# A change to a kernel

A Trainium2 kernel in raw Bass. Each change is traced through the code before it is run; then its result is given, and at the end why.

## The inputs

From the reference program:

~~~python
kernel_name = 'mk_adaln_d1_jaxref_r8_7783b9'
~~~

The reference program's inputs, by name, type and shape:

~~~text
L0_attn_x: float32 [4, 1024, 128]
L0_attn_Wqkv: float32 [128, 384]
L0_attn_Wproj: float32 [128, 128]
L0_attn_bproj: float32 [128]
L0_attn_alpha: float32 [16]
L0_attn_beta: float32 [16]
L0_attn_gamma: float32 [16]
L0_attn_A: float32 [4, 16, 16]
L0_attn_Wphi1: float32 [4, 16, 8]
L0_attn_bphi1: float32 [4, 8]
L0_attn_Wphi2: float32 [4, 8, 2]
L0_attn_bphi2: float32 [4, 2]
L0_attn_Wpsi1: float32 [4, 16, 16]
L0_attn_bpsi1: float32 [4, 16]
L0_attn_ln_g: float32 [4, 16]
L0_attn_ln_b: float32 [4, 16]
L0_attn_Wpsi2: float32 [4, 16, 2]
L0_attn_bpsi2: float32 [4, 2]
L0_attn_mixing: float32 [4]
L0_attn_temp_scale: float32 []
L0_ffn_W_in: float32 [128, 128]
L0_ffn_b_in: float32 [128]
L0_ffn_W_gate: float32 [128, 8]
L0_ffn_b_gate: float32 [8]
L0_ffn_W1: float32 [8, 128, 512]
L0_ffn_b1: float32 [8, 512]
L0_ffn_W2: float32 [8, 512, 128]
L0_ffn_b2: float32 [8, 128]
L0_ffn_W_out: float32 [128, 128]
L0_ffn_b_out: float32 [128]
L0_c: float32 [4, 128]
L0_wmod: float32 [128, 768]
~~~

## The kernel

This version passes the check below. Parts that the changes do not touch are left out, as marked.

~~~python
from contextlib import ExitStack
import concourse.bass as bass
from concourse import mybir
F32 = mybir.dt.float32
F32R = mybir.dt.float32r
ACT = mybir.ActivationFunctionType
ALU = mybir.AluOpType
X = mybir.AxisListType.X
P = 128
B, N, C = 4, 1024, 128
H, HD = 16, 8
T = 4
KI, KH, KO = 16, 8, 2
E, DM = 8, 512
NT = N // P
GH = 4
NG = H // GH
NI = B * NG
PARTS = 3 * HD
ROWS = PARTS + 2
HALF = 512
CH = DM // P
# ... lines 23 to 25 left out
UNITS = 16
# ... lines 27 to 34 left out
    back = [next(d for d in range(1, STEPS) if order[(s - d) % STEPS] == order[s]) for s in range(STEPS)]
    return order, back
# ... lines 37 to 43 stand in the diff
    def did(self, ins):
        ins.then_inc(self.sem, 1)
        self.n += 1
    def value(self):
        return self.n if self.base is None else self.base + self.n
    def wait(self):
        self.eng.wait_ge(self.sem, self.value())
    def link(self, ins):
        self.did(ins)
        self.wait()
    def enter(self, index, per):
        self.outer = (self.base, self.n)
        start = self.n if self.base is None else self.base + self.n
        self.base, self.n, self.per = index * per + start, 0, per
    def leave(self, times):
        assert self.n == self.per, (self.n, self.per)
        base, n = self.outer
        self.base, self.n = base, n + times * self.per
def build(nc, a, out):
    with ExitStack() as ctx:
        def sb(name, shape, dt=F32):
            return ctx.enter_context(nc.sbuf_tensor(name, shape, dt))
        sems = {}
        def sig(name):
            if name not in sems:
                sems[name] = ctx.enter_context(nc.semaphore(name))
            return sems[name]
        ps = ctx.enter_context(nc.psum_tensor("ps", [P, 8, HALF], F32))
        q_dram = nc.dram_tensor("q_dram", [B * H, ROWS, N], F32)
# ... lines 73 to 78 stand in the diff
        wmod = sb("wmod", [P, 6 * C]); cmod = sb("cmod", [B, C])
        b1rows = sb("b1rows", [E * CH, P]); b2 = sb("b2", [E, C])
        bproj_bc = sb("bproj_bc", [P, C]); bout_bc = sb("bout_bc", [P, C])
        bin_col = sb("bin_col", [P, 1]); bgate_bc = sb("bgate_bc", [P, E])
# ... lines 83 to 86 left out
        MB = B * H
        bphi2_bc = sb("bphi2_bc", [MB, HD]); bpsi1_bc = sb("bpsi1_bc", [MB, T * KI])
        lng_bc = sb("lng_bc", [MB, T * KI]); lnb_bc = sb("lnb_bc", [MB, T * KI])
# ... lines 90 to 102 stand in the diff
        xn = sb("xn", [P, NT, C]); hT = sb("hT", [P, N])
        hsum = sb("hsum", [P, 2 * B]); hmean = sb("hmean", [P, B])
        qk_hi = sb("qk_hi", [P, 2, N], F32R); qk_lo = sb("qk_lo", [P, 2, N], F32R)
        qkm = sb("qkm", [B, 2, C]); qk = sb("qk", [MB, KI]); qkT = sb("qkT", [KI, MB])
# ... lines 107 to 110 left out
        Q = [sb(f"Q{i}", [P, N], F32R) for i in range(2)]
        K = [sb(f"K{i}", [P, GH, N], F32R) for i in range(2)]
        V = [sb(f"V{i}", [P, NT, GH, 32]) for i in range(2)]
# ... lines 114 to 136 stand in the diff
            return (2, 3, 7)[B_BANK[s]]
        def a_bank(s, ffn):
            return s % 2 if ffn else (0, 1, 5)[A_BANK[s]]
        def tiles(i):
            return ps[:, i, :].rearrange("p (t c) -> p t c", c=P)
# ... lines 142 to 145 left out
        row = lambda v, n: v.partition_broadcast(n)
# ... lines 147 to 177 left out
        def _(sp):
            def load_group(it, p):
                for j in range(GH):
                    head = it * GH + j
# ... lines 182 to 189 stand in the diff
                    sp.dma_start(Q[p][PARTS + part:P:32, HALF * half:HALF * (half + 1)].rearrange(
                        "j (t n) -> j t n", n=P).bitcast(F32), mrows[16 * part:16 * part + 16, :]).then_inc(sig("max_rows"), 16)
            def store_heads(it, half):
                sp.wait_ge(sig("o_moved"), it * 2 + half + 2)
# ... lines 194 to 219 stand in the diff
            for dst, src in loads[:2]:
                sp.dma_start(dst, src).then_inc(sig("mod_loaded"), 16)
            for b in range(B):
                sp.dma_start(x_all[:, b * NT:(b + 1) * NT, :], a["L0_attn_x"][b].rearrange("(t p) c -> p t c", p=P)).then_inc(sig(f"x_loaded{b}"), 16)
# ... lines 224 to 232 stand in the diff
            load_expert(0, 0)
            with sp.Fori(0, B) as b:
                for r in range(2):
                    dram = (q_dram, k_dram)[r][:, :, :].rearrange("(b h) r n -> b h r n", h=H)[b]
                    sp.wait_ge(sig("lo_ready"), b * 4 + 3 + r + 1)
                    for part, src in enumerate(((qk_hi, qk_hi, qk_lo), (qk_hi, qk_lo, qk_hi))[r]):
                        sp.dma_start(dram[:, HD * part:HD * (part + 1), :], src[:, r, :].bitcast(F32)).then_inc(sig("qk_stored"), 16)
# ... lines 240 to 244 left out
            sp.wait_ge(sig("qk_stored"), B * 6 * 16 + 1)
            sp.wait_ge(sig("qk_zero"), 4)
            sp.wait_ge(sig("rows_stored"), 64)
            load_group(0, 0)
            sp.wait_ge(sig("fac_ready"), 1)
            sp.dma_start(fac_dram[:, :], fac[:, :]).then_inc(sig("fac_stored"), 16)
            sp.wait_ge(sig("fac_stored"), 16)
# ... lines 252 to 272 stand in the diff
            sp.wait_ge(sig("w_loaded0"), 32 * (NI + 1))
            sp.wait_ge(sig("qk_loaded"), 128 * (NI + 1))
            sp.wait_ge(sig("max_rows"), 32 * (2 * NI + 1))
        @block.tensor
        def _(pe):
            mm = nc.tensor.matmul
            def a_back(s, ffn):
                return 2 if ffn else A_BACK[s]
            def score_max(a_i, to, p):
                nt, mh, j = a_i // 8, a_i // 4 % 2, a_i % 4
                mm(bank(to), Q[p][:, P * nt:P * (nt + 1)], K[p][:, j, HALF * mh:HALF * (mh + 1)],
                   start=True, stop=True).then_inc(sig("max_scores"), 1)
# ... lines 285 to 305 stand in the diff
                    pe.wait_ge(sig("exps"), it * STEPS + 4 * (v + 1) + CREDIT["exps"])
                    if v == 0:
                        pe.wait_ge(sig("v_staged"), it + 1)
                    if mt == 0:
                        pe.wait_ge(sig("o_moved"), it * 2 + half + 1)
                    for j in range(GH):
                        m = mm(ps[32 * j:32 * j + 32, 4, :], V[p][:, mt, j, :], probs[:, 4 * (mt % 2) + j, :],
                               start=(mt == 0), stop=(mt == NT - 1), tile_position=(0, 32 * j))
                    m.then_inc(sig("pv_done"), 1)
                for s in range(STEPS):
                    if s == LAG:
                        pe.wait_ge(sig("qk_loaded"), it * 128 + 256)
                    pe.wait_ge(sig("maxed"), it * STEPS + AHEAD + s + 1 - a_back(s, ffn))
                    score_max((s - LAG) % STEPS, a_bank(s, ffn), p if s < LAG else 1 - p)
                    half, mt, j = s // 32, s % 32 // 4, s % 4
                    if s % 32 == 0:
                        pe.wait_ge(sig("max_rows"), it * 64 + 32 * half + 32)
                    pe.wait_ge(sig("exps"), it * STEPS + s + 1 - B_BACK[s] + CREDIT["exps"])
                    if s == TURN[0] + 4:
                        pe.wait_ge(sig("max_moved"), it * 2 + 2)
                    if s == TURN[1] + 4:
                        pe.wait_ge(sig("max_moved"), it * 2 + 3)
# ... lines 328 to 334 stand in the diff
                        expert_down(s // 4 - 1, fi)
                    if s in TURN:
                        last = max(i for i in range(s) if B_BANK[i] == 2)
                        pe.wait_ge(sig("exps"), it * STEPS + last + 1 + CREDIT["exps"])
                        move_max(it * 2 + 1 + TURN.index(s), None)
                if ffn:
                    expert_down(UNITS - 1, fi)
                pv(2 * NT - 1)
            def post(b):
                pe.wait_ge(sig("o_normed"), b + 1)
                for t in range(NT):
                    m = mm(ps[:, 4 + t // 4, P * (t % 4):P * (t % 4 + 1)], oc[:, P * t:P * (t + 1)], wproj_g[:, b, :], start=True, stop=True)
                    if t % 4 == 3:
                        m.then_inc(sig("proj_done"), 1)
                for t in range(NT):
                    pe.wait_ge(sig("h2_normed"), b * NT + t + 1)
# ... lines 351 to 353 left out
                for f in range(2):
                    pe.wait_ge(sig("h2_modded"), b * 2 + f + 1)
# ... lines 356 to 381 stand in the diff
                pe.wait_ge(sig("y_ready"), b * 2 + 2)
            pe.wait_ge(sig("ident"), 2)
            pe.wait_ge(sig("mod_loaded"), 32)
            nc.tensor.transpose(ps[:, 0, 0:B], cmod[:, :], ident[0:B, 0:B]).then_inc(sig("c_turned"), 1)
# ... lines 386 to 392 left out
            pe.wait_ge(sig("loaded"), 16 * len(loads[2:]))
            nc.tensor.transpose(ps[:, 4, 0:E * CH], b1rows[:, :], ident[0:E * CH, 0:E * CH]).then_inc(sig("b1_turned"), 1)
            pe.wait_ge(sig("b1_ready"), 1)
            with pe.Fori(0, B) as b:
                for t in range(NT):
                    pe.wait_ge(sig("x_normed"), b * NT + t + 1)
                    m = nc.tensor.transpose(ps[:, t // 4, P * (t % 4):P * (t % 4 + 1)], xn[:, t, :], ident[:, :])
                    if t % 4 == 3:
                        m.then_inc(sig("x_turned"), 1)
                pe.wait_ge(sig("lo_ready"), b * 4 + 1)
                pe.wait_ge(sig("v_kept"), b * 2 + 1)
                for f in range(2):
                    pe.wait_ge(sig("h_ready"), b * 2 + f + 1)
                    for r in range(2):
                        mm(bank(2 + 2 * r + f), wqkv[:, C * r:C * (r + 1)], hT[:, HALF * f:HALF * (f + 1)], start=True, stop=True).then_inc(sig("qk_done"), 1)
# ... lines 408 to 418 left out
            nc.tensor.transpose(ps[0:KI, 1, 0:MB], qk[:, :], ident[0:MB, 0:MB]).then_inc(sig("ka_pe"), 1)
            pe.wait_ge(sig("ka_sb"), 1)
            mm(ps[0:T * KI, 0, 0:MB], ka_a[:, :, :].rearrange("d t e -> d (t e)"), qkT[:, :], start=True, stop=True).then_inc(sig("ka_pe"), 1)
            pe.wait_ge(sig("lo_ready"), 4 * B + 1)
            mm(ps[0:T * KH, 2, 0:MB], ka_phi1[:, :, :].rearrange("d t e -> d (t e)"), qkT[:, :], start=True, stop=True).then_inc(sig("ka_pe"), 1)
            pe.wait_ge(sig("blocks_loaded"), 16 * len(blocks))
            pe.wait_ge(sig("ka_sb"), 2)
            mm(ps[0:MB, 3, 0:T * KI], axT[:, :], ka_psi1[:, :], start=True, stop=True).then_inc(sig("ka_pe"), 1)
            pe.wait_ge(sig("ka_phi"), 1)
            mm(ps[0:MB, 4, 0:HD], phiT[:, :], ka_phi2[:, :], start=True, stop=True).then_inc(sig("ka_pe"), 1)
            pe.wait_ge(sig("ka_gelu"), 1)
            nc.tensor.transpose(ps[0:T * KI, 5, 0:MB], psi[:, :, :].rearrange("m t g -> m (t g)"), ident[0:MB, 0:MB]).then_inc(sig("ka_pe"), 1)
            pe.wait_ge(sig("v_kept"), 2 * B + 1)
            pe.wait_ge(sig("ka_sb"), 3)
            mm(ps[0:MB, 6, 0:HD], psiT[:, :], ka_psi2[:, :], start=True, stop=True).then_inc(sig("ka_pe"), 1)
# ... lines 434 to 444 left out
            with pe.Fori(1, B) as b:
                with pe.Fori(0, NG // 2) as gp:
                    for p in range(2):
                        main(b * NG + gp * 2 + p, p, True, b * NG + gp * 2 + p - NG)
                finish(b - 1)
                post(b)
# ... lines 451 to 471 stand in the diff
                        act.wait_ge(sig("pv_done"), it * 16 + s // 4 + 1)
# ... lines 473 to 479 stand in the diff
                act.wait_ge(sig("h2_turned"), b * 2 + 2)
                for f in range(2):
# ... lines 482 to 501 stand in the diff
            act.wait_ge(sig("var1"), B * NT)
            act_fn(std[:, :], mv[:, :, 1], ACT.Sqrt, bias=eps_col[:, 0:1]).then_inc(sig("std1"), 1)
            act.wait_ge(sig("b1_ready"), 1)
            with act.Fori(0, B) as b:
                for f in range(2):
                    act.wait_ge(sig("x_turned"), b * 2 + f + 2)
                    act_fn(hT[:, HALF * f:HALF * (f + 1)], bank(f), ACT.Identity, scale=mod_col[:, 1, bass.ds(b, 1)], bias=mod_col[:, 0, bass.ds(b, 1)],
                           accum_out=hsum[:, bass.ds(b * 2 + f, 1)]).then_inc(sig("h_ready"), 1)
                act.wait_ge(sig("qk_stored"), b * 96 + 1)
                for f in range(2):
                    for r in range(2):
                        act.wait_ge(sig("qk_done"), b * 4 + 2 * f + r + 1)
                        act_fn(qk_hi[:, r, HALF * f:HALF * (f + 1)], bank(2 + 2 * r + f), ACT.Identity, scale=qk_scale[:, r:r + 1]).then_inc(sig("hi_ready"), 1)
                for f in range(2):
                    act.wait_ge(sig("v_done"), b * 2 + f + 1)
                    act_fn(v_all[:, bass.ds(b * NG, NG), 4 * f:4 * f + 4, :].rearrange("p g t c -> p t g c"), bank(6 + f).rearrange("p (t g c) -> p t g c", t=4, g=NG), ACT.Copy).then_inc(sig("v_kept"), 1)
            act.wait_ge(sig("means_done"), 1)
            for r in range(2):
                act_fn(qkm[:, r, :], ps[0:B, 0, C * r:C * (r + 1)], ACT.Copy).then_inc(sig("means_ready"), 1)
            act.wait_ge(sig("ka_pe"), 3)
            act_fn(phiT[:, :], ps[0:T * KH, 2, 0:MB], ACT.Silu, bias=ka_bphi1[:, 0:1]).then_inc(sig("ka_phi"), 1)
            act.wait_ge(sig("ka_var"), 1)
            act_fn(pst[:, :], psv[:, :], ACT.Sqrt, bias=eps_col[0:MB, 0:1], scale=1.0 / KI).then_inc(sig("ka_std"), 1)
            act.wait_ge(sig("ka_psi"), 1)
            act_fn(psi[:, :, :], psq[:, :, :], ACT.Gelu).then_inc(sig("ka_gelu"), 1)
            with act.Fori(0, NG // 2) as gp:
                for p in range(2):
                    main(gp * 2 + p, p, False, None)
            post(0)
            with act.Fori(1, B) as b:
# ... lines 532 to 544 stand in the diff
            tt, tsc, stt = nc.vector.tensor_tensor, nc.vector.tensor_scalar, nc.vector.scalar_tensor_tensor
            red = nc.vector.tensor_reduce
            def take_max(a_i, at, count):
                nt, mh, j = a_i // 8, a_i // 4 % 2, a_i % 4
                dve.wait_ge(sig("max_scores"), count + 1)
                red(mxp[:, nt, mh, j:j + 1], bank(at), X, ALU.max).then_inc(sig("maxed"), 1)
            def split_max(half, done, p, k, staged):
# ... lines 552 to 562 left out
                tt(mparts[:, 1, :], mrow[:, :], mparts[:, 0, :].bitcast(F32), ALU.subtract).then_inc(sig("max_parts"), 1)
            def move_max(count, stored):
                dve.wait_ge(sig("max_turned"), count + 1)
# ... lines 566 to 582 stand in the diff
                    dve.wait_ge(sig(f"o_stored{half}"), it * 64 + 1)
                    nc.vector.tensor_copy(oT[:, half, :], bank(4)).then_inc(sig("o_moved"), 1)
                for s in range(STEPS):
                    take_max((s - LAG) % STEPS, a_bank(s, ffn), it * STEPS + AHEAD + s)
                    if s == LAG - 1:
                        split_max(1, it * STEPS + AHEAD + s + 1, p, it * 2 + 1, it + 1)
                    if s == LAG + 31:
                        split_max(0, it * STEPS + AHEAD + s + 1, 1 - p, it * 2 + 2, it + 2)
                    if s == 22:
                        move_max(it * 2 + 1, it * 64 + 32)
                    if s == 54:
# ... lines 594 to 603 stand in the diff
                ch.link(nc.vector.reciprocal(den[:, :], den[:, :]))
                dve.wait_ge(sig("fac_loaded"), 16 * B)
                stt(oc[:, :], oc[:, :], vfac[:, bass.ds(b, 1)], den[:, :], ALU.mult, ALU.mult).then_inc(sig("o_normed"), 1)
                dve.wait_ge(sig("xg_ready"), b + 1)
                dve.wait_ge(sig("y_ready"), b * 2)
                for f in range(2):
                    dve.wait_ge(sig("proj_done"), b * 2 + f + 1)
                    ch.did(tt(x1[:, 4 * f:4 * f + 4, :], tiles(4 + f), xg[:, 4 * f:4 * f + 4, :], ALU.add))
                ch.wait()
# ... lines 613 to 619 stand in the diff
                dve.wait_ge(sig("std2"), b + 1)
                ch.link(nc.vector.reciprocal(sd2[:, :], sd2[:, :]))
# ... lines 622 to 627 stand in the diff
                tt(lg[:, :, :], lg[:, :, :], over_experts(gm), ALU.subtract).then_inc(sig("logits_shifted"), 1)
                dve.wait_ge(sig("logit_exps"), b + 1)
                ch.link(red(gm[:, :], pr[:, :, :], X, ALU.add))
                ch.link(nc.vector.reciprocal(gm[:, :], gm[:, :]))
                ch.link(tt(pr[:, :, :], pr[:, :, :], over_experts(gm), ALU.mult))
                for src, pick in ((pr, g1), (g0, g2)):
# ... lines 634 to 637 left out
                    ch.link(tt(pick[:, :, :], pick[:, :, :], over_experts(gm), ALU.is_equal))
                    if pick is g1:
                        ch.link(stt(g0[:, :, :], g1[:, :, :], -2.0, pr[:, :, :], ALU.mult, ALU.add))
                ch.link(tt(g1[:, :, :], g1[:, :, :], g2[:, :, :], ALU.add))
# ... lines 642 to 648 stand in the diff
                dve.wait_ge(sig("stored"), b * 16 + 1)
                dve.wait_ge(sig("x1b_ready"), b + 1)
                for f in range(2):
                    dve.wait_ge(sig("wout_done"), b * 2 + f + 2)
                    tt(y[:, 4 * f:4 * f + 4, :], tiles(5 + f), x1[:, 4 * f:4 * f + 4, :], ALU.add).then_inc(sig("y_ready"), 1)
            nc.vector.memset(eps_col[:, :], EPS).then_inc(sig("eps_set"), 1)
            for i in range(E):
# ... lines 656 to 662 stand in the diff
            for i in range(2):
# ... lines 664 to 687 left out
            dve.wait_ge(sig("loaded"), 16 * len(loads[2:]))
# ... lines 689 to 700 left out
            nc.vector.tensor_copy(b1T[:, :], ps[:, 4, 0:E * CH]).then_inc(sig("b1_ready"), 1)
            with dve.Fori(0, B) as b:
                dve.wait_ge(sig("x_turned"), b * 2 + 1)
                for t in range(NT):
                    i = b * NT + t
                    tsc(xn[:, t, :], x_all[:, i, :], mv[:, bass.ds(i, 1), 0], rstd[:, bass.ds(i, 1)], ALU.subtract, ALU.mult).then_inc(sig("x_normed"), 1)
# ... lines 707 to 728 left out
            red(psv[:, :], psq[:, :, :], X, ALU.add).then_inc(sig("ka_var"), 1)
# ... lines 730 to 733 left out
            tt(psq[:, :, :], psq[:, :, :], grp(lnb_bc), ALU.add).then_inc(sig("ka_psi"), 1)
# ... lines 735 to 743 left out
            tsc(fac[:, :], fac[:, :], 1.0, gamma_col[:, 0:1], ALU.add, ALU.mult).then_inc(sig("fac_ready"), 1)
# ... lines 745 to 756 left out
            with dve.Fori(1, B) as b:
                ch.enter(b - 1, NG * PER + POST)
                with dve.Fori(0, NG // 2) as gp:
                    inner = Chain(dve, ch.sem)
                    inner.base, inner.n = ch.base + gp * (2 * PER), 0
                    keep, ch = ch, inner
# ... lines 763 to 765 left out
                    ch = keep
                ch.n += NG * PER
                finish(b - 1)
                post(b)
# ... lines 770 to 803 stand in the diff
                for t in range(NT):
                    m = nc.gpsimd.tensor_tensor(x1[:, t, :], x1[:, t, :], bout_g[:, b, :], ALU.add)
                m.then_inc(sig("x1b_ready"), 1)
            nc.gpsimd.memset(ident[:, :], 0.0).then_inc(sig("ident"), 1)
            for w in (ka_phi2, ka_psi1, ka_psi2):
                nc.gpsimd.memset(w[:, :], 0.0).then_inc(sig("blocks_zero"), 1)
            pool.wait_ge(sig("ident"), 1)
            nc.gpsimd.affine_select(out=ident[:, :], in_=ident[:, :], compare_op=ALU.not_equal, fill=1.0,
                                    base=0, pattern=[[-1, P]], channel_multiplier=1).then_inc(sig("ident"), 1)
            pool.wait_ge(sig("v_ones"), 2)
            pool.wait_ge(sig("loaded"), 16 * len(loads[2:]))
            pool.wait_ge(sig("b1_ready"), 1)
# ... lines 816 to 821 stand in the diff
                    main(gp * 2 + p, p, False, 0, gp * 2 + p)
# ... lines 823 to 839 stand in the diff
    from concourse import mybir as _mybir
# ... lines 841 to 851 left out
~~~

## The check

Each version is built for the chip and then run in the instruction-level simulator with its race detector on. The run must end, and the outputs must be finite and agree with the reference within bounds. A version can fail by a data race, a semaphore race, a deadlock, NaN or inf, wrong values, a read of memory that it has not written, or a refusal by the build. The simulator fills memory that was never written with NaN and refuses most reads of bytes that still belong to an earlier tile.

## Change 1, to the kernel above

~~~diff
--- before.py
+++ after.py
@@ -37,7 +37,7 @@
 TURN = (20, 52)
 B_BANK, B_BACK = rotation([s + i for s in TURN for i in range(4)])
 A_BANK, A_BACK = rotation(())
-CREDIT = {"exps": 8, "w2_done": 2, "pv_done": 2, "o_moved": 1, "relus": 1, "moe_added": 1, "x_turned": 1, "lo_ready": 1, "v_kept": 1, "qk_stored": 1, "wout_done": 1, "stored": 1, "o_stored0": 1, "o_stored1": 1}
+CREDIT = {"exps": 8, "w2_done": 2, "pv_done": 2, "o_moved": 1, "relus": 1, "w_split1": 1, "moe_taken": 1, "moe_added": 2, "x_turned": 1, "lo_ready": 1, "v_kept": 1, "qk_stored": 1, "wout_done": 1, "stored": 1, "o_stored0": 1, "o_stored1": 1}
 class Chain:
     def __init__(self, eng, sem):
         self.eng, self.sem, self.n, self.base = eng, sem, 0, None
@@ -73,6 +73,7 @@
         k_dram = nc.dram_tensor("k_dram", [B * H, ROWS, N], F32)
         o_dram = nc.dram_tensor("o_dram", [B * H, 2 * HD, N], F32)
         mean_dram = nc.dram_tensor("mean_dram", [2, B, C], F32)
+        route_dram = nc.dram_tensor("route_dram", [E, N], F32)
         fac_dram = nc.dram_tensor("fac_dram", [B * H, HD], F32)
         wqkv = sb("wqkv", [P, 3 * C]); wproj = sb("wproj", [P, C])
         win = sb("win", [P, C]); wout = sb("wout", [P, C]); wgate = sb("wgate", [P, E])
@@ -90,13 +91,14 @@
         bpsi2_bc = sb("bpsi2_bc", [MB, HD]); mix_bc = sb("mix_bc", [MB, T])
         temp_bc = sb("temp_bc", [MB, 1]); gamma_col = sb("gamma_col", [MB, 1])
         ident = sb("ident", [P, P]); rev = sb("rev", [P, E])
-        siluT = sb("siluT", [P, B]); silu_bc = sb("silu_bc", [P, B, P])
+        siluT = sb("siluT", [P, B])
         mod_col = sb("mod_col", [P, 4, B])
         gate_bc = sb("gate_bc", [P, 2, B * C])
         wproj_g = sb("wproj_g", [P, B, C]); wout_g = sb("wout_g", [P, B, C])
         bproj_g = sb("bproj_g", [P, B, C]); bout_g = sb("bout_g", [P, B, C])
         b1T = sb("b1T", [P, E * CH])
-        eps_col = sb("eps_col", [P, 1]); qk_scale = sb("qk_scale", [P, 2]); credit = sb("credit", [P, 16])
+        eps_col = sb("eps_col", [P, 1]); qk_scale = sb("qk_scale", [P, 2]); credit = sb("credit", [P, len(CREDIT) + 1])
+        pool_wait = sb("pool_wait", [P, 1])
         x_all = sb("x_all", [P, B * NT, C]); v_all = sb("v_all", [P, NI, NT, GH * HD])
         stats = sb("stats", [P, B * NT, 6]); mv = sb("mv", [P, B * NT, 2])
         std = sb("std", [P, B * NT]); rstd = sb("rstd", [P, B * NT])
@@ -114,23 +116,28 @@
         beta_g = [sb(f"beta_g{i}", [P, GH]) for i in range(2)]
         probs = sb("probs", [P, 8, HALF])
         gt0, gt1 = probs[:, 0:2, :], probs[:, 2:4, :]
+        silu_bc = probs[:, 4, :].rearrange("p (b n) -> p b n", b=B)
         mxp = sb("mxp", [P, NT, 2, GH]); mx = sb("mx", [P, 16]); mxb = sb("mxb", [P, 16])
         mrow = sb("mrow", [P, 16]); mparts = sb("mparts", [P, 2, 16], F32R)
         mrows = sb("mrows", [32, P])
         oT = sb("oT", [P, 2, HALF])
-        w1 = [sb(f"w1_{i}", [P, DM]) for i in range(2)]
-        w2 = [sb(f"w2_{i}", [P, CH, C]) for i in range(2)]
+        w_raw = [sb(f"w_raw{i}", [P, DM + CH * C]) for i in range(2)]
+        w_hi, w_lo = qk_hi, qk_lo
         b1s = [sb(f"b1s{i}", [P, 2, CH]) for i in range(2)]
-        rts = [sb(f"rts{i}", [P, 2, NT]) for i in range(2)]
-        mid = sb("mid", [P, 2, HALF])
+        mid_hi = sb("mid_hi", [P, 2, HALF], F32R); mid_lo = sb("mid_lo", [P, 2, HALF], F32R)
+        x_space = x_all[:, :, :].rearrange("p t c -> p (t c)")
+        route_bc = [x_space[:, N * i:N * (i + 1)] for i in range(2)]
+        weighted = x_space[:, 2 * N:3 * N].rearrange("p (i n) -> p i n", i=2)
+        mid = x_space[:, 3 * N:4 * N].rearrange("p (i n) -> p i n", i=2)
         oc = sb("oc", [P, N]); den = sb("den", [P, N])
         xg = sb("xg", [P, NT, C]); x1 = sb("x1", [P, NT, C])
         st2 = sb("st2", [P, NT, 6]); mv2 = sb("mv2", [P, NT, 2]); sd2 = sb("sd2", [P, NT])
-        tT = sb("tT", [P, N])
+        t_raw = oc
+        t_hi = sb("t_hi", [P, N], F32R); t_lo = sb("t_lo", [P, N], F32R)
         lg = sb("lg", [P, NT, E]); pr = sb("pr", [P, NT, E]); g0 = sb("g0", [P, NT, E])
         g1 = sb("g1", [P, NT, E]); g2 = sb("g2", [P, NT, E]); gm = sb("gm", [P, NT])
         route = sb("route", [P, NT, E]); routeT = sb("routeT", [E, N])
-        acc = sb("acc", [P, NT, C]); accT = sb("accT", [P, N]); y = sb("y", [P, NT, C])
+        accT = sb("accT", [P, N]); y = sb("y", [P, NT, C])
         def bank(i):
             return ps[:, i, :]
         def b_bank(s):
@@ -182,8 +189,16 @@
                     sp.dma_start(Q[p][32 * j:32 * j + ROWS, :].bitcast(F32), q_dram[head]).then_inc(sig("qk_loaded"), 16)
                     sp.dma_start(K[p][32 * j:32 * j + ROWS, j, :].bitcast(F32), k_dram[head]).then_inc(sig("qk_loaded"), 16)
             def load_expert(e, u):
-                sp.dma_start(w1[u][:, :], a["L0_ffn_W1"][e]).then_inc(sig(f"w_loaded{u}"), 16)
-                sp.dma_start(w2[u][:, :, :], a["L0_ffn_W2"][e].rearrange("(c p) d -> p c d", p=P)).then_inc(sig(f"w_loaded{u}"), 16)
+                sp.dma_start(w_raw[u][:, 0:DM], a["L0_ffn_W1"][e]).then_inc(sig(f"w_loaded{u}"), 16)
+                sp.dma_start(w_raw[u][:, DM:].rearrange("p (c d) -> p c d", d=C), a["L0_ffn_W2"][e].rearrange("(c p) d -> p c d", p=P)).then_inc(sig(f"w_loaded{u}"), 16)
+            def load_routes(g, fi, batches):
+                sp.wait_ge(sig("route_stored"), batches * 16)
+                sp.wait_ge(sig("moe_taken"), fi * 4 + 1)
+                for u in range(2):
+                    sp.dma_start(route_bc[u], row(route_dram[g * 2 + u], P)).then_inc(sig("route_loaded"), 16)
+            def load_residual(b):
+                sp.wait_ge(sig("h2_normed"), b * NT)
+                sp.dma_start(xg[:, :, :], a["L0_attn_x"][b].rearrange("(t p) c -> p t c", p=P)).then_inc(sig("xg_loaded"), 16)
             def max_rows(count, p, half):
                 sp.wait_ge(sig("max_moved"), count + 1)
                 for part in range(2):
@@ -194,26 +209,28 @@
                 for j in range(GH):
                     sp.dma_start(o_dram[it * GH + j, :, HALF * half:HALF * (half + 1)],
                                  oT[32 * j:32 * j + 2 * HD, half, :]).then_inc(sig(f"o_stored{half}"), 16)
-            def main(it, p, ffn, g, fi):
+            def main(it, p, ffn, g, fi, b=None):
                 sp.wait_ge(sig("exps"), it * STEPS + CREDIT["exps"])
                 load_group((it + 1) % NI, 1 - p)
                 if ffn:
-                    sp.wait_ge(sig("w2_done"), fi * UNITS + 2)
+                    load_routes(g, fi, b)
+                    sp.wait_ge(sig("w_split1"), fi + 1)
                     load_expert(g * 2 + 1, 1)
+                    sp.wait_ge(sig("w_split0"), fi + 1)
+                    load_expert((g * 2 + 2) % E, 0)
                 max_rows(it * 2 + 1, p, 1)
                 store_heads(it, 0)
                 max_rows(it * 2 + 2, 1 - p, 0)
-                if ffn:
-                    sp.wait_ge(sig("w2_done"), fi * UNITS + UNITS // 2 + 2)
-                    load_expert((g * 2 + 2) % E, 0)
                 store_heads(it, 1)
             def post(b):
-                sp.wait_ge(sig("proj_done"), b * 2)
+                sp.wait_ge(sig("logits"), b)
                 sp.wait_ge(sig("o_stored0"), (b + 1) * NG * GH * 16 + 1)
                 sp.wait_ge(sig("o_stored1"), (b + 1) * NG * GH * 16 + 1)
                 o_b = o_dram[:, :, :].rearrange("(b h) r n -> b h r n", h=H)[b]
                 sp.dma_start(oc[:, :], o_b[:, 0:HD, :]).then_inc(sig("o_loaded"), 16)
                 sp.dma_start(den[:, :], o_b[:, HD:2 * HD, :]).then_inc(sig("o_loaded"), 16)
+                sp.wait_ge(sig("route_rows"), b * 2 + 2)
+                sp.dma_start(route_dram[:, :], routeT[:, :]).then_inc(sig("route_stored"), 16)
             def finish(b, n):
                 sp.wait_ge(sig("y_ready"), 2 * n + 2)
                 sp.dma_start(out[b].rearrange("(t p) c -> p t c", p=P), y[:, :, :]).then_inc(sig("stored"), 16)
@@ -224,9 +241,9 @@
             for dst, src in loads[2:]:
                 sp.dma_start(dst, src).then_inc(sig("loaded"), 16)
             sp.wait_ge(sig("row_values"), 2)
-            for dram, src in ((q_dram, acc), (k_dram, y)):
+            for dram, src in ((q_dram, accT[0:B * H, :]), (k_dram, y[0:B * H, :, :].rearrange("p t c -> p (t c)"))):
                 for part in range(2):
-                    sp.dma_start(dram[:, PARTS + part, :], src[0:B * H, :, :].rearrange("p t c -> p (t c)")).then_inc(sig("rows_stored"), 16)
+                    sp.dma_start(dram[:, PARTS + part, :], src).then_inc(sig("rows_stored"), 16)
             sp.wait_ge(sig("blocks_zero"), 3)
             for dst, src in blocks:
                 sp.dma_start(dst, src).then_inc(sig("blocks_loaded"), 16)
@@ -252,21 +269,24 @@
             for b in range(B):
                 sp.dma_start(vfac[:, b:b + 1], fac_dram[b * H:(b + 1) * H, :].rearrange("h (d o) -> (h d) o", o=1)).then_inc(sig("fac_loaded"), 16)
             max_rows(0, 0, 0)
+            load_residual(0)
             with sp.Fori(0, NG // 2) as gp:
                 for p in range(2):
                     main(gp * 2 + p, p, False, None, None)
             post(0)
             with sp.Fori(1, B) as b:
+                load_residual(b)
                 with sp.Fori(0, NG // 2) as gp:
                     for p in range(2):
                         g = gp * 2 + p
-                        main(b * NG + g, p, True, g, b * NG + g - NG)
+                        main(b * NG + g, p, True, g, b * NG + g - NG, b)
                 finish(b - 1, b - 1)
                 post(b)
             with sp.Fori(0, NG) as g:
-                sp.wait_ge(sig("w2_done"), g * UNITS + (NI - NG) * UNITS + 2)
+                load_routes(g, g + (NI - NG), B)
+                sp.wait_ge(sig("w_split1"), g + (NI - NG) + 1)
                 load_expert(g * 2 + 1, 1)
-                sp.wait_ge(sig("w2_done"), g * UNITS + (NI - NG) * UNITS + UNITS // 2 + 2)
+                sp.wait_ge(sig("w_split0"), g + (NI - NG) + 1)
                 load_expert((g * 2 + 2) % E, 0)
             finish(B - 1, B - 1)
             sp.wait_ge(sig("stored"), B * 16 + 1)
@@ -285,21 +305,24 @@
             def move_max(count, n):
                 pe.wait_ge(sig("max_parts"), count + 1)
                 nc.tensor.transpose(ps[0:32, 7, 0:P], mparts[:, :, :].rearrange("p a b -> p (a b)").bitcast(F32), ident[:, :]).then_inc(sig("max_turned"), 1)
-            def expert_up(q, base, fi):
+            def in_parts(to, w, w_other, x, x_other, start, stop):
+                mm(to, w, x, start=start, stop=False)
+                mm(to, w_other, x, start=False, stop=False)
+                return mm(to, w, x_other, start=False, stop=stop)
+            def expert_up(q, to, fi, depth=1):
                 u, th, c = q // 8, q // 4 % 2, q % 4
                 if q % 8 == 0:
-                    pe.wait_ge(sig(f"w_loaded{u}"), fi * 32 + 32)
-                pe.wait_ge(sig("relus"), fi * UNITS + q + 1)
-                mm(bank(5), w1[u][:, P * c:P * (c + 1)], tT[:, HALF * th:HALF * (th + 1)], start=True, stop=True).then_inc(sig("w1_done"), 1)
+                    pe.wait_ge(sig(f"w_split{u}"), fi + 1 + u)
+                pe.wait_ge(sig("relus"), fi * UNITS + q + 2 - depth)
+                w, tok = slice(P * c, P * (c + 1)), slice(HALF * th, HALF * (th + 1))
+                in_parts(bank(to), w_hi[:, u, w], w_lo[:, u, w], t_hi[:, tok], t_lo[:, tok], True, True).then_inc(sig("w1_done"), 1)
             def expert_down(q, fi):
                 u, th, c = q // 8, q // 4 % 2, q % 4
-                pe.wait_ge(sig("relus"), fi * UNITS + q + 2)
+                pe.wait_ge(sig("mid_split"), fi * UNITS + q + 1)
                 if c == 0:
-                    pe.wait_ge(sig("moe_added"), fi * 4 + q // 4 + 1)
-                for tt in range(4):
-                    m = mm(ps[:, 6, P * tt:P * (tt + 1)], mid[:, q % 2, P * tt:P * (tt + 1)], w2[u][:, c, :],
-                           start=(c == 0 and tt == 0), stop=(c == CH - 1), skip_group_check=True)
-                m.then_inc(sig("w2_done"), 1)
+                    pe.wait_ge(sig("moe_taken"), fi * 4 + q // 4 + 1)
+                w = slice(DM + C * c, DM + C * (c + 1))
+                in_parts(bank(6), w_hi[:, u, w], w_lo[:, u, w], mid_hi[:, q % 2, :], mid_lo[:, q % 2, :], c == 0, c == CH - 1).then_inc(sig("w2_done"), 1)
             def main(it, p, ffn, fi):
                 def pv(v):
                     half, mt = v // NT, v % NT
@@ -328,7 +351,7 @@
                     mm(bank(b_bank(s)), K[p][:, j, P * mt:P * (mt + 1)], Q[p][:, HALF * half:HALF * (half + 1)],
                        start=True, stop=True).then_inc(sig("scores"), 1)
                     if ffn and s % 4 == 0:
-                        expert_up(s // 4, None, fi)
+                        expert_up(s // 4, 5, fi)
                     if s % 4 == 3 and s > 3:
                         pv(s // 4 - 1)
                     if ffn and s % 4 == 2 and s > 4:
@@ -356,26 +379,21 @@
                     mm(bank(f), win[:, :], hT[:, HALF * f:HALF * (f + 1)], start=True, stop=True).then_inc(sig("win_done"), 1)
                 pe.wait_ge(sig("t_ready"), b * 2 + 2)
                 for t in range(NT):
-                    m = mm(ps[:, 2, E * t:E * (t + 1)], tT[:, P * t:P * (t + 1)], wgate[:, :], start=True, stop=True)
+                    m = mm(ps[:, 2, E * t:E * (t + 1)], t_raw[:, P * t:P * (t + 1)], wgate[:, :], start=True, stop=True)
                 m.then_inc(sig("logits"), 1)
                 pe.wait_ge(sig("routed"), b + 1)
                 for t in range(NT):
                     m = nc.tensor.transpose(ps[0:E, 4 + t // 4, P * (t % 4):P * (t % 4 + 1)], route[:, t, :], ident[:, :])
                 m.then_inc(sig("route_turned"), 1)
                 pe.wait_ge(sig("route_rows"), b * 2 + 2)
-                for t in range(NT):
-                    m = mm(ps[:, 6 + t // 4, P * (t % 4):P * (t % 4 + 1)], routeT[:, P * t:P * (t + 1)], b2[:, :], start=True, stop=True)
+                for f in range(2):
+                    m = mm(bank(6 + f), b2[:, :], routeT[:, HALF * f:HALF * (f + 1)], start=True, stop=True)
                 m.then_inc(sig("b2_mixed"), 1)
                 pe.wait_ge(sig("moe_started"), b * 2 + 2)
+                pe.wait_ge(sig("t_split"), b * 2 + 2)
             def finish(b):
-                pe.wait_ge(sig("moe_added"), b * 16 + 17)
-                for t in range(NT):
-                    m = nc.tensor.transpose(ps[:, 2 + t // 4, P * (t % 4):P * (t % 4 + 1)], acc[:, t, :], ident[:, :])
-                    if t % 4 == 3:
-                        m.then_inc(sig("moe_turned"), 1)
-                for t in range(NT):
-                    if t % 4 == 0:
-                        pe.wait_ge(sig("moe_cols"), b * 2 + t // 4 + 1)
+                pe.wait_ge(sig("moe_added"), b * 16 + 16 + CREDIT["moe_added"])
+                for t in range(NT):
                     m = mm(ps[:, 5 + t // 4, P * (t % 4):P * (t % 4 + 1)], accT[:, P * t:P * (t + 1)], wout_g[:, b, :], start=True, stop=True)
                     if t % 4 == 3:
                         m.then_inc(sig("wout_done"), 1)
@@ -451,21 +469,24 @@
             with pe.Fori(0, NG) as g:
                 fi = g + (NI - NG)
                 for q in range(UNITS):
-                    expert_up(q, None, fi)
-                    if q:
-                        expert_down(q - 1, fi)
-                expert_down(UNITS - 1, fi)
+                    expert_up(q, (0, 1, 5, 7)[q % 4], fi, 4 if q >= 3 else 1)
+                    if q >= 2:
+                        expert_down(q - 2, fi)
+                for q in range(UNITS - 2, UNITS):
+                    expert_down(q, fi)
             finish(B - 1)
         @block.scalar
         def _(act):
             act_fn = nc.scalar.activation
-            def relu(q, pf, fi):
+            def relu(q, at, pf, fi):
                 u, c = q // 8, q % 4
                 if q == 0:
                     act.wait_ge(sig("ffn_staged"), fi + 1)
                 act.wait_ge(sig("w1_done"), fi * UNITS + q + 1)
                 act.wait_ge(sig("w2_done"), fi * UNITS + q + 1)
-                act_fn(mid[:, q % 2, :], bank(5), ACT.Relu, bias=b1s[pf][:, u, c:c + 1]).then_inc(sig("relus"), 1)
+                for dst in (mid_hi, mid):
+                    m = act_fn(dst[:, q % 2, :], bank(at), ACT.Relu, bias=b1s[pf][:, u, c:c + 1])
+                m.then_inc(sig("relus"), 1)
             def main(it, p, ffn, fi):
                 for s in range(STEPS):
                     if s % 4 == 0:
@@ -473,7 +494,7 @@
                     act.wait_ge(sig("scores"), it * STEPS + s + 1)
                     act_fn(probs[:, s % 8, :], bank(b_bank(s)), ACT.Exp).then_inc(sig("exps"), 1)
                     if ffn and s % 4 == 0:
-                        relu(s // 4, p, fi)
+                        relu(s // 4, 5, p, fi)
             def post(b):
                 act.wait_ge(sig("var2"), b * NT + NT)
                 act_fn(sd2[:, :], mv2[:, :, 1], ACT.Sqrt, bias=eps_col[:, 0:1]).then_inc(sig("std2"), 1)
@@ -482,20 +503,18 @@
                     act_fn(hT[:, HALF * f:HALF * (f + 1)], bank(6 + f), ACT.Identity, scale=mod_col[:, 3, bass.ds(b, 1)], bias=mod_col[:, 2, bass.ds(b, 1)]).then_inc(sig("h2_modded"), 1)
                 for f in range(2):
                     act.wait_ge(sig("win_done"), b * 2 + f + 1)
-                    act_fn(tT[:, HALF * f:HALF * (f + 1)], bank(f), ACT.Identity, bias=bin_col[:, 0:1]).then_inc(sig("t_ready"), 1)
+                    act_fn(t_raw[:, HALF * f:HALF * (f + 1)], bank(f), ACT.Identity, bias=bin_col[:, 0:1]).then_inc(sig("t_ready"), 1)
+                for f in range(2):
+                    act_fn(t_hi[:, HALF * f:HALF * (f + 1)], bank(f), ACT.Identity, bias=bin_col[:, 0:1]).then_inc(sig("t_hi_ready"), 1)
                 act.wait_ge(sig("logits_shifted"), b + 1)
                 act_fn(pr[:, :, :], lg[:, :, :], ACT.Exp).then_inc(sig("logit_exps"), 1)
                 act.wait_ge(sig("route_turned"), b + 1)
+                act.wait_ge(sig("route_stored"), b * 16)
                 for f in range(2):
                     act_fn(routeT[:, HALF * f:HALF * (f + 1)], ps[0:E, 4 + f, :], ACT.Copy).then_inc(sig("route_rows"), 1)
                 act.wait_ge(sig("b2_mixed"), b + 1)
                 for f in range(2):
-                    act_fn(acc[:, 4 * f:4 * f + 4, :], tiles(6 + f), ACT.Copy).then_inc(sig("moe_started"), 1)
-            def finish(b):
-                act.wait_ge(sig("wout_done"), b * 2 + 1)
-                for f in range(2):
-                    act.wait_ge(sig("moe_turned"), b * 2 + f + 1)
-                    act_fn(accT[:, HALF * f:HALF * (f + 1)], bank(2 + f), ACT.Copy).then_inc(sig("moe_cols"), 1)
+                    act_fn(accT[:, HALF * f:HALF * (f + 1)], bank(6 + f), ACT.Copy).then_inc(sig("moe_started"), 1)
             act.wait_ge(sig("c_turned"), 1)
             act_fn(siluT[:, :], ps[:, 0, 0:B], ACT.Silu).then_inc(sig("silu_ready"), 1)
             act.wait_ge(sig("eps_set"), 1)
@@ -532,13 +551,11 @@
                 with act.Fori(0, NG // 2) as gp:
                     for p in range(2):
                         main(b * NG + gp * 2 + p, p, True, b * NG + gp * 2 + p - NG)
-                finish(b - 1)
                 post(b)
             with act.Fori(0, NG // 2) as gp:
                 for p in range(2):
                     for q in range(UNITS):
-                        relu(q, p, gp * 2 + p + (NI - NG))
-            finish(B - 1)
+                        relu(q, (0, 1, 5, 7)[q % 4], p, gp * 2 + p + (NI - NG))
         @block.vector
         def _(dve):
             ch = Chain(dve, sig("dve_steps"))
@@ -566,17 +583,12 @@
                 if stored is not None:
                     dve.wait_ge(sig("max_rows"), stored)
                 nc.vector.tensor_copy(mrows[:, :], ps[0:32, 7, 0:P]).then_inc(sig("max_moved"), 1)
-            def moe_add(k, pf, fi, batches):
+            def weigh(k, fi):
                 u, th = k // 2, k % 2
-                if k == 0:
-                    dve.wait_ge(sig("moe_started"), batches * 2)
                 dve.wait_ge(sig("w2_done"), fi * UNITS + 4 * k + 6)
-                dve.wait_ge(sig("ffn_staged"), fi + 1)
+                dve.wait_ge(sig("route_loaded"), fi * 32 + 32)
                 dve.wait_ge(sig("moe_added"), fi * 4 + k + 1)
-                for i in range(4):
-                    t = 4 * th + i
-                    m = stt(acc[:, t, :], ps[:, 6, P * i:P * (i + 1)], rts[pf][:, u, t:t + 1], acc[:, t, :], ALU.mult, ALU.add)
-                m.then_inc(sig("moe_added"), 1)
+                tt(weighted[:, k % 2, :], bank(6), route_bc[u][:, HALF * th:HALF * (th + 1)], ALU.mult).then_inc(sig("moe_taken"), 1)
             def main(it, p, ffn, fi, b):
                 def o_move(half):
                     dve.wait_ge(sig("pv_done"), it * 16 + 8 * half + 10)
@@ -594,10 +606,10 @@
                         move_max(it * 2 + 2, it * 64 + 64)
                     if s == 37:
                         o_move(0)
-                    if ffn and s % 16 == 5 and s > 16:
-                        moe_add(s // 16 - 1, p, fi, b)
+                    if ffn and s % 16 == 3 and s > 16:
+                        weigh(s // 16 - 1, fi)
                 if ffn:
-                    moe_add(3, p, fi, b)
+                    weigh(3, fi)
                 o_move(1)
             def post(b):
                 dve.wait_ge(sig("o_loaded"), b * 32 + 32)
@@ -613,7 +625,7 @@
                 for t in range(NT):
                     ch.did(nc.vector.bn_stats(st2[:, t, :], x1[:, t, :]))
                 ch.wait()
-                nc.vector.memset(credit[:, 15:16], 0.0)
+                nc.vector.memset(credit[:, len(CREDIT):], 0.0)
                 for t in range(NT):
                     nc.vector.bn_aggr(mv2[:, t, :], st2[:, t, :]).then_inc(sig("var2"), 1)
                 dve.wait_ge(sig("var2"), b * NT + NT)
@@ -622,6 +634,9 @@
                 dve.wait_ge(sig("h2_turned"), b * 2)
                 for t in range(NT):
                     tsc(xn[:, t, :], x1[:, t, :], mv2[:, t, 0:1], sd2[:, t:t + 1], ALU.subtract, ALU.mult).then_inc(sig("h2_normed"), 1)
+                for f in range(2):
+                    dve.wait_ge(sig("t_hi_ready"), b * 2 + f + 1)
+                    tt(t_lo[:, HALF * f:HALF * (f + 1)], t_raw[:, HALF * f:HALF * (f + 1)], t_hi[:, HALF * f:HALF * (f + 1)].bitcast(F32), ALU.subtract).then_inc(sig("t_split"), 1)
                 dve.wait_ge(sig("logits"), b + 1)
                 ch.link(tt(lg[:, :, :], ps[:, 2, 0:NT * E].rearrange("p (t e) -> p t e", e=E), over_tiles(bgate_bc), ALU.add))
                 ch.link(red(gm[:, :], lg[:, :, :], X, ALU.max))
@@ -642,7 +657,7 @@
                 ch.link(tt(pr[:, :, :], pr[:, :, :], g1[:, :, :], ALU.mult))
                 ch.link(red(gm[:, :], pr[:, :, :], X, ALU.add))
                 ch.link(nc.vector.reciprocal(gm[:, :], gm[:, :]))
-                dve.wait_ge(sig("ffn_staged"), b * NG)
+                dve.wait_ge(sig("route_turned"), b)
                 tt(route[:, :, :], pr[:, :, :], over_experts(gm), ALU.mult).then_inc(sig("routed"), 1)
             POST = 1 + 2 + NT + 1 + 2 + 3 + 11 + 4
             def finish(b):
@@ -656,7 +671,7 @@
                 nc.vector.memset(rev[:, i:i + 1], float(E - i)).then_inc(sig("rev_set"), 1)
             dve.wait_ge(sig("rev_set"), E)
             ch.did(nc.vector.memset(qk_scale[:, 1:2], 1.0))
-            nc.vector.memset(acc[:, :, :], 0.0).then_inc(sig("row_values"), 1)
+            nc.vector.memset(accT[:, :], 0.0).then_inc(sig("row_values"), 1)
             nc.vector.memset(y[:, :, :], 1.0).then_inc(sig("row_values"), 1)
             for i, (name, n) in enumerate(CREDIT.items()):
                 nc.vector.memset(credit[:, i:i + 1], 0.0).then_inc(sig(name), n)
@@ -770,34 +785,70 @@
                 ch.leave(B - 1)
             with dve.Fori(0, NG // 2) as gp:
                 for p in range(2):
-                    for k in range(4):
-                        moe_add(k, p, gp * 2 + p + (NI - NG), B)
+                    fi = gp * 2 + p + (NI - NG)
+                    for q in range(UNITS):
+                        dve.wait_ge(sig("relus"), fi * UNITS + q + 2)
+                        tt(mid_lo[:, q % 2, :], mid[:, q % 2, :], mid_hi[:, q % 2, :].bitcast(F32), ALU.subtract).then_inc(sig("mid_split"), 1)
+                        if q % 4 == 1 and q > 1:
+                            weigh(q // 4 - 1, fi)
+                    weigh(3, fi)
             finish(B - 1)
         @block.gpsimd
         def _(pool):
+            ch = Chain(pool, sig("pool_steps"))
             def stage(group, p):
                 for j in range(GH):
                     m = nc.gpsimd.tensor_copy(V[p][:, :, j, 0:HD], v_all[:, group, :, HD * j:HD * (j + 1)])
                 m.then_inc(sig("v_staged"), 1)
                 nc.gpsimd.tensor_copy(beta_g[p][:, :], beta_bc[:, bass.ds(group * GH, GH)]).then_inc(sig("beta_staged"), 1)
-            def stage_ffn(p, g):
-                nc.gpsimd.tensor_copy(b1s[p][:, :, :].rearrange("p u c -> p (u c)"), b1T[:, bass.ds(g * 2 * CH, 2 * CH)])
-                for u in range(2):
-                    m = nc.gpsimd.tensor_copy(rts[p][:, u, :], route[:, :, g * 2 + u])
-                m.then_inc(sig("ffn_staged"), 1)
+            def stage_biases(p, g):
+                nc.gpsimd.tensor_copy(b1s[p][:, :, :].rearrange("p u c -> p (u c)"), b1T[:, bass.ds(g * 2 * CH, 2 * CH)]).then_inc(sig("ffn_staged"), 1)
+            PIECES = 4
+            sub = nc.gpsimd.tensor_tensor
+            def split_weights(u, piece, loaded, free):
+                if piece == 0:
+                    pool.wait_ge(sig(f"w_loaded{u}"), loaded)
+                    if free is not None:
+                        pool.wait_ge(sig("w2_done"), free)
+                        sub(pool_wait[:, :], ident[:, 0:1], ident[:, 0:1], ALU.mult)
+                size = (DM + CH * C) // PIECES
+                part = slice(piece * size, (piece + 1) * size)
+                ch.link(nc.gpsimd.tensor_copy(w_hi[:, u, part], w_raw[u][:, part]))
+                m = sub(w_lo[:, u, part], w_raw[u][:, part], w_hi[:, u, part].bitcast(F32), ALU.subtract)
+                if piece == PIECES - 1:
+                    m.then_inc(sig(f"w_split{u}"), 1)
+            def add_weighted(k, fi, batches):
+                pool.wait_ge(sig("moe_taken"), fi * 4 + k + 2)
+                if k == 0:
+                    pool.wait_ge(sig("moe_started"), batches * 2)
+                th = slice(HALF * (k % 2), HALF * (k % 2 + 1))
+                pool.wait_ge(sig("moe_added"), fi * 4 + k + CREDIT["moe_added"])
+                sub(accT[:, th], accT[:, th], weighted[:, k % 2, :], ALU.add).then_inc(sig("moe_added"), 1)
+            def ffn_steps(fi, batches, split):
+                for q in range(UNITS):
+                    if split:
+                        pool.wait_ge(sig("relus"), fi * UNITS + q + 2)
+                        sub(mid_lo[:, q % 2, :], mid[:, q % 2, :], mid_hi[:, q % 2, :].bitcast(F32), ALU.subtract).then_inc(sig("mid_split"), 1)
+                    if q < PIECES:
+                        split_weights(1, q, fi * 32 + 32, fi * UNITS + 2)
+                    if 10 <= q < 10 + PIECES:
+                        split_weights(0, q - 10, fi * 32 + 64, fi * UNITS + 10)
+                    if q % 4 == 1 and q > 1:
+                        add_weighted(q // 4 - 1, fi, batches)
+                add_weighted(3, fi, batches)
             def main(it, p, ffn, b, g):
                 if ffn:
                     pool.wait_ge(sig("exps"), it * STEPS - STEPS + CREDIT["exps"])
-                    pool.wait_ge(sig("o_moved"), it * 2 - 1)
-                    pool.wait_ge(sig("routed"), b)
-                    stage_ffn(p, g)
+                    stage_biases(p, g)
                 pool.wait_ge(sig("pv_done"), it * 16 + 2)
                 pool.wait_ge(sig("maxed"), it * STEPS + AHEAD)
                 stage((it + 1) % NI, 1 - p)
+                if ffn:
+                    ffn_steps(it - NG, b, True)
             def residual(b):
-                pool.wait_ge(sig("h2_normed"), b * NT)
-                for t in range(NT):
-                    m = nc.gpsimd.tensor_tensor(xg[:, t, :], x_all[:, b * NT + t, :], bproj_g[:, b, :], ALU.add)
+                pool.wait_ge(sig("xg_loaded"), b * 16 + 16)
+                for t in range(NT):
+                    m = nc.gpsimd.tensor_tensor(xg[:, t, :], xg[:, t, :], bproj_g[:, b, :], ALU.add)
                 m.then_inc(sig("xg_ready"), 1)
             def residual2(b):
                 pool.wait_ge(sig("h2_normed"), b * NT + NT)
@@ -816,6 +867,9 @@
             pool.wait_ge(sig("v_kept"), 2 + 1)
             stage(0, 0)
             pool.wait_ge(sig("v_kept"), 2 * B + 1)
+            pool.wait_ge(sig("qk_stored"), B * 6 * 16 + 1)
+            for piece in range(PIECES):
+                split_weights(0, piece, 32, None)
             residual(0)
             with pool.Fori(0, NG // 2) as gp:
                 for p in range(2):
@@ -823,17 +877,26 @@
             residual2(0)
             with pool.Fori(1, B) as b:
                 residual(b)
+                ch.enter(b - 1, NG * 2 * PIECES)
                 with pool.Fori(0, NG // 2) as gp:
+                    inner = Chain(pool, ch.sem)
+                    inner.base = ch.base + gp * (4 * PIECES)
+                    keep, ch = ch, inner
                     for p in range(2):
                         main(b * NG + gp * 2 + p, p, True, b, gp * 2 + p)
+                    assert inner.n == 4 * PIECES
+                    ch = keep
+                ch.n += NG * 2 * PIECES
+                ch.leave(B - 1)
                 residual2(b)
-            pool.wait_ge(sig("routed"), B)
             with pool.Fori(0, NG // 2) as gp:
+                ch.enter(gp, 4 * PIECES)
                 for p in range(2):
                     fi = gp * 2 + p + (NI - NG)
                     pool.wait_ge(sig("relus"), fi * UNITS - UNITS + 1)
-                    pool.wait_ge(sig("moe_added"), fi * 4 - 3)
-                    stage_ffn(p, gp * 2 + p)
+                    stage_biases(p, gp * 2 + p)
+                    ffn_steps(fi, B, False)
+                ch.leave(NG // 2)
 def kernel(**inputs):
     import numpy as _np
     import concourse.bacc as _bacc
~~~

### Trace

1. Hunks, in order.
- `CREDIT` adds `w_split1` 1 and `moe_taken` 1, and `moe_added` becomes 2. `credit` becomes 17 columns wide.
- New `route_dram`. `silu_bc` becomes a view of `probs[:, 4]`.
- `w_raw` replaces `w1`/`w2`. `w_hi`/`w_lo` are `qk_hi`/`qk_lo`.
- New `mid_hi`, `mid_lo`, `t_hi` and `t_lo`. `route_bc`, `weighted` and `mid` are views of `x_all`. `t_raw` is `oc`. `acc` and `rts` go.
- SP: weight, route and residual loads, and a `route_dram` store.
- PE: three-term F32R products in banks 5 and 6, and tail banks 0, 1, 5, 7.
- ACT: two relus per unit, `t_hi`, `accT` from banks 6 and 7; its `finish` goes.
- DVE: `weigh`, `t_lo`, tail `mid_lo`.
- Pool: weight split, `mid_lo`, `add_weighted`, and a second `Chain`.

2. Shapes. `DM + CH * C` = 512 + 512 = 1024, which is the row of `qk_hi[:, u, :]`. `x_space` has 32*128 = 4096 elements, cut into four pieces of 1024. `silu_bc` needs 4*128 = 512, one `probs` slot, and `gt0`/`gt1` hold only slots 0 to 3. `expert_down` gives `w2.T @ mid` = [C, 512 tokens], and b2 gives `b2.T @ routeT` = [C, 512]. Both match `accT`, which `finish` uses as the already transposed operand. Orientation closes.

3. Space. Removed: silu 2048, rts 128, acc 4096. Added: mid 4096, t 4096, and about 40 for `pool_wait` and `credit`. The weights are equal at 8192. Net growth is about 1960 bytes per partition. Several buffer declarations are left out, so the total cannot be formed. The printed large buffers come to roughly 200 KiB of the 208 KiB usable, so a refusal is not excluded.

4. Do the aliases meet live data? The last printed `x_all` reads are the `xn` lines of the set-up loop. The residual now comes from DRAM by `load_residual`, and `mid` and `route_bc` are first written at group 4. `qk_hi` and `qk_lo` are stored under `qk_stored`. Pool waits `B * 6 * 16 + 1` = 385, all 24 stores plus the credit, before its first split. `silu_bc` is read by PE in set-up, and the `Exp` writing slot 4 waits `scores` from later matmuls; the Trainium skill says matmuls complete in program order. These close.

5. `oc` as `t_raw`. SP's next load waits `logits >= b`, so PE has read it. The DVE `t_lo` read has no direct wait, but SP also waits `o_stored0`/`o_stored1` for batch b, whose stores follow `o_moved`, issued by DVE after the earlier `post`. ACT writes `t_raw` after `win_done`, which PE issues after the projection's reads of `oc`. Closed.

6. Weights, fi = 0. The initial split waits `w_loaded0` 32 and makes `w_split0` 1, which `expert_up` with u = 0 needs (0+1+0). SP waits `w_split1 >= 1`, met by the credit, and loads expert 1. Pool at q = 0 waits `w_loaded1` 32 and `w2_done` 2. After q = 3 `w_split1` is 2, as `fi + 1 + u` demands at PE q = 8. Slot 0 is overwritten at Pool q = 10 under `w2_done >= fi*16 + 10`, which is credit 2 plus eight downs, the last readers of u = 0. At fi = 15 `w_loaded0` must be 544 = 32*17, the same as the closing wait. Closed.

7. Does the Pool chain count right? Four initial links give n = 4. One group makes 2*4 = 8, a `gp` trip 16 = `4 * PIECES`, a batch 32 = `NG * 2 * PIECES`. After `leave(3)` n = 100; the tail trips are 16 each, and both asserts hold. `pool_wait` reads `ident`, which was ordered by `b1_ready` through PE's transposes.

8. Unit buffers. `relu(q)` waits `w2_done >= fi*16 + q + 1`: credit 2 plus downs through q-2, so the `mid_hi` slot is free. Down q-2 itself waited `mid_split`, so `mid` and `mid_lo` of that slot are free too. The split waits `relus >= fi*16 + q + 2`; the increment sits on the second activation, and ACT's queue is strict FIFO.

9. `weigh` and `add_weighted`. With fi = 0, k = 0, `w2_done` 6 is four downs, and `route_loaded` 32 is both rows. `moe_added` >= 1 is met by credit 2. For k = 2 it needs 3, so add 0 has finished with `weighted[:, 0]`. Add k waits `moe_added >= fi*4 + k + 2`, hence every earlier add. PE's down 4 waits `moe_taken` 2, credit plus weigh 0, before restarting bank 6. `finish(0)` waits 18 = 2 + 16.

10. Is there a cycle in `main`? Down 3 is issued at s = 18 and weigh 0 at DVE s = 19; PE reaches down 4 at s = 22. Weigh 1 at s = 35 follows down 7 at s = 34, and weigh 2 at s = 51 follows down 11 at s = 50. Pool at q = 5 puts `mid_split` 6 out before waiting for weigh 0, which needs only splits 0 to 3. Staging V and beta comes before `ffn_steps`, so `split_max` is fed. At the next group SP waits `moe_taken >= fi*4 + 1`; weigh 3 precedes the `o_move(1)` that SP has already waited for. No cycle.

11. Tail banks. With depth 4, `expert_up(q)` waits `relus >= fi*16 + q - 2`, credit 1 plus relus 0 to q-4, the former reader of bank `q % 4`. For q < 3 it waits for all earlier relus. Before group 12, PE has waited `t_split` (banks 0 and 1 read by ACT), `route_rows` (bank 5) and `moe_started` (banks 6 and 7). DVE at q = 5 waits relu 5, which needs down 3; down 4 waits weigh 0, and DVE then runs it. At q = 13 the same holds with down 11. No PSUM overlap and no wait cycle.

12. Routes and residual. `routeT` is rewritten after `route_stored >= b*16`. `route_dram` is rewritten after earlier loads were consumed by DVE before `o_moved`. `route` is rewritten after `route_turned >= b`. `load_residual(b)` waits `h2_normed >= b*NT`, after the old `xg` was read; Pool waits `xg_loaded` b*16+16. `accT` zeros reach `q_dram` long before ACT overwrites them, because SP waits `rows_stored` 64 before the first group. With ACT's `finish` gone, `wout_done` is still guarded by the DVE waits.

13. Operands. Pool touches only SBUF. `weigh` has one PSUM input. Products pair F32R with F32R, written as F32R by ACT, DVE or Pool. `in_parts` opens with `start` once per bank and adds hi·hi, lo·hi and hi·lo, leaving out only the tiny lo·lo term. Values should hold.

14. Weighing. No printed line leads to a failure. The riskiest new access is the reuse of `qk_hi` and `qk_lo` for weights, closed by `pool.wait_ge(sig("qk_stored"), B * 6 * 16 + 1)` at first and by `w2_done` after. The residual doubt is the SBUF total, which the left-out declarations hide. The forecast is a pass.

Verdict before the run: it passes the check (chance of passing: 76 in 100).

### Result

The version passed the check.

## Why change 1 passed

A near version deadlocked:

~~~text
DeadlockException: Deadlock detected!
simulate(): machine quiescent with 13 timeline(s) still parked — deadlock:
  Core 0: PE waits for DVE, DVE waits for PE.
  The program has branches, so an instruction said to be still to come may never run.
  Core 0: PE is stuck at I-2852 (Matmult, kernel.py:310): mid_split (Sem178) is 11 and must be >= 12. DVE I-8136 (TensorTensor, kernel.py:792) would add 1, but comes 319 instructions after I-7491, where DVE is stuck; 63 more instructions would add to it.
[cut]
~~~

From that version to this one:

~~~diff
--- before.py
+++ after.py
@@ -217,10 +217,9 @@
                     sp.wait_ge(sig("w_split1"), fi + 1)
                     load_expert(g * 2 + 1, 1)
+                    sp.wait_ge(sig("w_split0"), fi + 1)
+                    load_expert((g * 2 + 2) % E, 0)
                 max_rows(it * 2 + 1, p, 1)
                 store_heads(it, 0)
                 max_rows(it * 2 + 2, 1 - p, 0)
-                if ffn:
-                    sp.wait_ge(sig("w_split0"), fi + 1)
-                    load_expert((g * 2 + 2) % E, 0)
                 store_heads(it, 1)
             def post(b):
~~~

The place most easily broken is the reload of expert slot 0. In a first FFN group (`fi = 0`) Pool finishes unit 10, which makes `mid_split` 11, and then `split_weights(0, q - 10, fi * 32 + 64, ...)` waits for `w_loaded0` 64. That load must not depend on later PE work. In this version SP issues it under `w_split0 >= fi + 1`, met by Pool's initial split, ahead of both `max_rows` calls.

In the near version it came after `max_rows(it * 2 + 2, 1 - p, 0)`, which waits `max_moved` `it * 2 + 3`. DVE supplies that in `move_max` at s = 54, after PE's transpose at s = 52. PE at s = 50 runs `expert_down(11)` and needs `mid_split` 12: Pool waits for SP, SP for DVE, DVE for PE.

The PE entry of the message fits: PE stuck with `mid_split` 11, needing 12. DVE is likely parked at s = 51 on `max_scores`. The DVE adder it lists is likely the tail's, and the headline's "PE waits for DVE" likely comes from it; inside the group Pool adds. The Pool and SP entries are cut, so those two links come from the code. Deciding rule, from the code: a load that an in-order queue needs must not stand behind a wait whose release needs work that this queue does only after the load.

On a chip. No chip run of this version is shown, and a pass in the simulator leaves that open.

The trace in hindsight. The forecast was right. No step that the verdict rests on is shown false. Steps 6 and 10 carry the verdict, but neither follows the deciding chain: step 6 settles the `w_loaded0` counts, and step 10 ends "No cycle" after testing Pool at q = 5 and the `weigh` order, without Pool's q = 10 wait and SP's place before `max_rows`. Its conclusion holds; that closure is missing. Step 3's "roughly 200 KiB" agrees with the printed shapes but leaves out the hidden declarations; the pass settles that the build found room. Its "about 40" is 8 bytes by the printed shapes, net 1928; any padding is not printed. The other recounted values agree, among them 385, 544, n = 100 and 18.

To carry over. When a weight load moves on a DMA-issuing queue, list every wait ahead of it on that queue and check that none needs a step that the load's consumer lets PE reach only after the load.
